# A change to a kernel

A Trainium2 kernel in raw Bass. Each change is traced through the code before it is run; then its result is given, and at the end why.

## The inputs

The reference program's inputs, by name, type and shape:

~~~text
L0_attn_x: float32 [2, 1024, 128]
L0_attn_W_qkv_v: float32 [32, 128]
L0_attn_W_qkv_u: float32 [384, 32]
L0_attn_W_o_v: float32 [32, 128]
L0_attn_W_o_u: float32 [128, 32]
L0_ffn_gate_w: float32 [128, 32]
L0_ffn_shared_gate_w: float32 [128, 256]
L0_ffn_shared_up_w: float32 [128, 256]
L0_ffn_shared_down_w: float32 [256, 128]
L0_ffn_routed_gate_w: float32 [32, 128, 256]
L0_ffn_routed_up_w: float32 [32, 128, 256]
L0_ffn_routed_down_w: float32 [32, 256, 128]
~~~

## The kernel

This version passes the check below. Parts that the changes do not touch are left out, as marked.

~~~python
from contextlib import ExitStack
import concourse.bass as bass
from concourse import mybir
F32 = mybir.dt.float32
BF16 = mybir.dt.bfloat16
I32 = mybir.dt.int32
U32 = mybir.dt.uint32
ALU = mybir.AluOpType
ACT = mybir.ActivationFunctionType
AX_X = mybir.AxisListType.X
P = 128
BANK = 512
TILES = 16
QUADS = TILES // 4
TOKENS = TILES * P
EXPERTS = 32
INNER = 256
WROW = 3 * INNER
PAGE = P // 2
TURNS = EXPERTS
SLOTS = 2 * TURNS * PAGE
assert (TOKENS - 1) // PAGE <= TURNS
ROW = P + 4
BLANKS = 4
BATCH_TILES = TILES // 2
NOWHERE = 4 * TOKENS
EPS = 1e-5
SH_AHEAD = (3, 4)
RSQRT_SEED = 0x5F3759DF
TWO_BF16_ONES = 0x3F803F80
NEWTON_STEPS = 3
HEADS = 16
HD = 8
SEQ = 1024
GH = 4
GROUPS = 2 * HEADS // GH
UNITS = 2 * GROUPS
CHUNKS = SEQ // P
QW = 512
PARTS = 2
WEIGHED = QW // PARTS
STEPS = CHUNKS * GH
AHEAD = 8
MBLOCKS = GH * QW // P
STACKS = GROUPS // 2
Q_OF_K = (3, 2, 1)
QK_ROWS = sum(Q_OF_K) * HD
M_ROWS = 3
HALF = P // 2
SCALE = float(HD) ** -0.5
HEAD_OF_STEP = (2, 3, 0, 1)
GROUP_OF = [u // 2 for u in range(UNITS // 2)] + [STACKS + u % STACKS for u in range(UNITS // 2)]
HALF_OF = [u % 2 for u in range(UNITS // 2)] + [u // STACKS for u in range(UNITS // 2)]
QUAD_OF = [2 * (g // STACKS) + half for g, half in zip(GROUP_OF, HALF_OF)]
UNITS_BEFORE = [max(u for u in range(UNITS) if QUAD_OF[u] == g) + 1 for g in range(QUADS)]
FIRST_TILES = 4 * (QUADS - 1)
TILES_OF = ((0, TILES // 2), (TILES // 2, TILES), (0, FIRST_TILES), (FIRST_TILES, TILES))
def max_block(s):
    low_high, pair_of_tile, tile = s % 2, s // 2 % 2, s // 4
    return 2 * low_high + pair_of_tile, tile
def blocks_beside(u, c):
    at = [MBLOCKS * (u + 1) + AHEAD + 2 * c + i for i in range(2)]
    return [j for j in at if j < MBLOCKS * UNITS]
SCORE_BANKS = (4, 5, 7)
LATE_BANKS = (4, 5, 7, 3)
M_LATE, O_LATE = 2, 0
O_CHUNK, M_CHUNK = 2, 5
def head_of(u, c, k):
    return (HEAD_OF_STEP if blocks_beside(u, c) else (2, 0, 3, 1))[k]
def bank_users():
    users, core, late = [(("m", 0), SCORE_BANKS[0])], 1, 0
    for u in range(UNITS):
        for c in range(CHUNKS):
            for k in range(GH):
                if blocks_beside(u, c):
                    users.append((("score", STEPS * u + GH * c + k), SCORE_BANKS[core % 3]))
                    core += 1
                else:
                    users.append((("score", STEPS * u + GH * c + k), LATE_BANKS[late % 4]))
                    late += 1
            if c == O_CHUNK and u:
                users.append((("o", u - 1), O_LATE if u == UNITS - 1 else SCORE_BANKS[core % 3]))
                core += 1
            if c == M_CHUNK and u + 1 < UNITS:
                users.append((("m", u + 1), M_LATE if u == UNITS - 2 else SCORE_BANKS[core % 3]))
                core += 1
    return users + [(("o", UNITS - 1), SCORE_BANKS[0])]
BANK_OF, USER_BEFORE, last_user = {}, {}, {}
for user, at in bank_users():
    BANK_OF[user] = at
    USER_BEFORE[user] = last_user.get(at)
    last_user[at] = user
class Tally:
    def __init__(self, sem):
        self.sem, self.base, self.n = sem, 0, 0
    def done(self, ins):
        ins.then_inc(self.sem, 1)
        self.n += 1
        return self.base + self.n
def ring_signals(n, j, r):
    tiles_per_ffn = len(range(r % 4, TURNS, 4))
    return 16 * n * tiles_per_ffn + 4 * (j - r % 4)
def at_least(eng, sem, value):
    if not isinstance(value, int) or value > 0:
        eng.wait_ge(sem, value)
def build(nc, x_in, w_qkv_v, w_qkv_ut, w_o_v, w_o_ut, gate_w, sh_gate, sh_up, sh_down, r_gate, r_up, r_down, out):
    def quad_rows(rows, g):
        part = rows[g // 2 * BATCH_TILES * P:(g // 2 + 1) * BATCH_TILES * P, :].rearrange("(p t) h -> p t h", t=BATCH_TILES)
        return part[:, 4 * (g % 2):4 * (g % 2) + 4, :]
    x_rows = x_in.rearrange("b s h -> (b s) h")
    out_rows = out.rearrange("b s h -> (b s) h")
    with ExitStack() as ctx:
        def sb(name, shape, dt=F32):
            return ctx.enter_context(nc.sbuf_tensor(name, shape, dt))
        def sem(name):
            return ctx.enter_context(nc.semaphore(name))
        rows_dram = [nc.dram_tensor(f"rows{n}", (SLOTS, ROW), F32, kind="Internal").ap() for n in range(2)]
        y_dram = [nc.dram_tensor(f"y{n}", (TOKENS, P), F32, kind="Internal").ap() for n in range(2)]
        q_dram = nc.dram_tensor("q_parts", (3, P, 2 * SEQ), BF16, kind="Internal").ap()
        k_dram = nc.dram_tensor("k_parts", (3, 2 * P, SEQ), BF16, kind="Internal").ap()
        pair = [ctx.enter_context(nc.psum_tensor(f"pair{i}", [P, 2 * BANK], F32)) for i in range(2)]
        bank = [pair[i // 2][:, i % 2 * BANK:(i % 2 + 1) * BANK] for i in range(4)]
        bank += [ctx.enter_context(nc.psum_tensor(f"bank{i}", [P, BANK], F32))[:, :] for i in range(4, 8)]
        w_exp = sb("w_exp", [P, EXPERTS * WROW])
        w_sh = sb("w_sh", [P, WROW])
        gate_sb = sb("gate_sb", [P, EXPERTS])
        wv_sb = sb("wv_sb", [32, P])
        wut_sb = sb("wut_sb", [32, 3 * P])
        wov_sb = sb("wov_sb", [32, P])
        wout_sb = sb("wout_sb", [32, P])
        w_qkv = sb("w_qkv", [P, 3 * P])
        w_out = sb("w_out", [P, P])
        xres = sb("xres", [P, TILES, P])
        xn = sb("xn", [P, TILES, ROW])
        xnT = sb("xnT", [P, TOKENS])
        identf = sb("identf", [P, P])
        identb = sb("identb", [P, P], BF16)
        before = sb("before", [P, P], BF16)
        onesb = sb("onesb", [P, P], BF16)
        iota_i = sb("iota_i", [P, EXPERTS], I32)
        rev = sb("rev", [P, EXPERTS])
        slot_tile_i = sb("slot_tile_i", [P, 1], I32)
        slot_tile = sb("slot_tile", [P, 1])
        zeros = sb("zeros", [P, EXPERTS + 1])
        empty_row = sb("empty_row", [P, ROW])
        stats = sb("stats", [P, TILES, 6])
        mv = sb("mv", [P, TILES, 2])
        var = sb("var", [P, TILES])
        seed = sb("seed", [P, TILES], I32)
        rstd = sb("rstd", [P, TILES])
        newton = sb("newton", [P, TILES])
        shift = sb("shift", [P, TILES])
        top = sb("top", [P, TILES])
        rtop = sb("rtop", [P, TILES])
        escore = sb("escore", [P, TILES])
        score = sb("score", [P, TILES])
        count_i = sb("count_i", [P, EXPERTS], I32)
        spare_to = sb("spare_to", [P, 2 * EXPERTS + 1])
        spare_at = sb("spare_at", [P, EXPERTS])
        first_slot = sb("first_slot", [P, TILES])
        base_e = sb("base_e", [P, EXPERTS])
        full_to = sb("full_to", [P, EXPERTS])
        count_2 = sb("count_2", [P, EXPERTS], I32)
        more_i = sb("more_i", [P, EXPERTS + 1], I32)
        spare_2 = sb("spare_2", [P, EXPERTS])
        base_2 = sb("base_2", [P, EXPERTS])
        below = sb("below", [P, 2 * EXPERTS])
        eid = sb("eid", [P, 1])
        eid_wrap = sb("eid_wrap", [P, 1])
        slot_f = sb("slot_f", [P, TILES])
        slot_i = sb("slot_i", [P, TILES], I32)
        woff = sb("woff", [1, P], I32)
        xe = [sb(f"xe{i}", [P, ROW]) for i in range(4)]
        xeT = [sb(f"xeT{i}", [P, P]) for i in range(2)]
        yb = [sb(f"yb{i}", [P, P]) for i in range(4)]
        slot_token = sb("slot_token", [P, 8], I32)
        arena = sb("arena", [P, 8 * BANK])
        silu_sb = [arena[:, i * BANK:(i + 1) * BANK] for i in range(2)]
        h_sh = [[arena[:, (2 + 2 * i + c) * BANK:(3 + 2 * i + c) * BANK] for c in range(2)] for i in range(2)]
        h_sb = [arena[:, 6 * BANK + i * INNER:6 * BANK + (i + 1) * INNER] for i in range(2)]
        hT_sb = [arena[:, 7 * BANK + i * INNER:7 * BANK + (i + 1) * INNER] for i in range(2)]
        part_sb = [arena[:, i * 768:(i + 1) * 768].bitcast(BF16).rearrange("p (c t) -> p c t", c=3) for i in range(4)]
        rest_sb = [arena[:, (6 + i) * BANK:(7 + i) * BANK] for i in range(2)]
        prob = [arena[:, i * BANK:(i + 1) * BANK] for i in range(8)]
        arena2 = sb("arena2", [P, 2, CHUNKS, GH, 32])
        flat2 = arena2[:, :, :, :, :].rearrange("p a c h d -> p (a c h d)")
        by_tile = lambda a: a.rearrange("p (t e) -> p t e", e=EXPERTS)
        v_grp = [arena2[:, i] for i in range(2)]
        v_all = sb("v_all", [P, GROUPS, CHUNKS * GH * (HD + 1)])
        v_all5 = v_all[:, :, :].rearrange("p g (c h d) -> p g c h d", c=CHUNKS, h=GH)
        q_stack = [sb(f"q_stack{i}", [P, 2, 2, QW], BF16) for i in range(STACKS)]
        k_stack = [sb(f"k_stack{i}", [P, 2, SEQ], BF16) for i in range(STACKS)]
        blank_rows = q_stack[2][:, :, :, :].rearrange("p a l t -> p (a l t)").bitcast(F32)[:, 0:BLANKS * ROW]
        y_part = lambda i: q_stack[i][:, :, :, :].rearrange("p a l t -> p (a l t)").bitcast(F32)
        y_back = [y_part(3 * (g // 2))[:, g % 2 * BANK:(g % 2 + 1) * BANK].rearrange("p (t h) -> p t h", h=P) for g in range(QUADS)]
        late = [q_stack[i][:, :, :, :].rearrange("p a l t -> p (a l t)").bitcast(F32) for i in range(2)]
        hit = [by_tile(flat2[:, 0:512]), by_tile(late[0][:, 0:512])]
        cand = [by_tile(flat2[:, 512:1024]), by_tile(late[0][:, 512:1024])]
        place = [by_tile(flat2[:, 1024:1536]), by_tile(late[1][:, 0:512])]
        onehot = [flat2[:, 1536:1792].bitcast(BF16), late[1][:, 512:768].bitcast(BF16)]
        rowmax = [sb(f"rowmax{i}", [P, MBLOCKS]) for i in range(2)]
        mrest = sb("mrest", [P, MBLOCKS])
        mpart = sb("mpart", [P, P], BF16)
        mT = sb("mT", [3 * MBLOCKS, P], BF16)
        oT = sb("oT", [P, QW])
        rden = sb("rden", [P, 4, GH])
        x_loaded = [sem(f"x_loaded{g}") for g in range(QUADS)]
        small_loaded = sem("small_loaded")
        experts_loaded = sem("experts_loaded")
        consts_ready = sem("consts_ready")
        stacks_cleared = sem("stacks_cleared")
        prefilled = [sem(f"prefilled{n}") for n in range(2)]
        weights_ps = sem("weights_ps")
        weights_sb = sem("weights_sb")
        dve_own = sem("dve_own")
        pool_own = sem("pool_own")
        rstd_ready = sem("rstd_ready")
        xn_ready = sem("xn_ready")
        xn_act_ready = sem("xn_act_ready")
        out_ready = sem("out_ready")
        xnT_ps = sem("xnT_ps")
        xnT_ready = sem("xnT_ready")
        logits_ready = sem("logits_ready")
        top_ready = sem("top_ready")
        escore_ready = sem("escore_ready")
        score_ready = sem("score_ready")
        rows_weighed = sem("rows_weighed")
        onehot_ready = sem("onehot_ready")
        ranks_ready = sem("ranks_ready")
        eid_ready = sem("eid_ready")
        eid_row = sem("eid_row")
        woff_ready = sem("woff_ready")
        slots_ready = sem("slots_ready")
        scattered = sem("scattered")
        shg_ps = sem("shg_ps")
        shsilu_sb = sem("shsilu_sb")
        shh_sb = sem("shh_sb")
        shy_ps = sem("shy_ps")
        shy_added = sem("shy_added")
        xe_loaded = [sem(f"xe_loaded{i}") for i in range(4)]
        xeT_ps = sem("xeT_ps")
        xeT_sb = sem("xeT_sb")
        gu_ps = sem("gu_ps")
        silu_done = sem("silu_done")
        h_done = sem("h_done")
        hT_ps = sem("hT_ps")
        hT_done = sem("hT_done")
        y_ps = sem("y_ps")
        y_done = sem("y_done")
        ids_done = sem("ids_done")
        y_stored = [sem(f"y_stored{i}") for i in range(4)]
        stores_begun = sem("stores_begun")
        y_loaded = [sem(f"y_loaded{g}") for g in range(QUADS)]
        qk_ps = sem("qk_ps")
        part0_sb = sem("part0_sb")
        rest_ready = sem("rest_ready")
        rest_pool_ready = sem("rest_pool_ready")
        part1_sb = sem("part1_sb")
        part2_sb = sem("part2_sb")
        parts_stored = [sem(f"parts_stored{i}") for i in range(4)]
        v_ps = sem("v_ps")
        v_sb = sem("v_sb")
        v_act_sb = sem("v_act_sb")
        stack_loaded = [sem(f"stack_loaded{i}") for i in range(STACKS)]
        vgrp_ready = sem("vgrp_ready")
        smax_ps = sem("smax_ps")
        smax_read = sem("smax_read")
        mparts_ready = sem("mparts_ready")
        mT_ps = sem("mT_ps")
        mT_ready = sem("mT_ready")
        m_loaded = [sem(f"m_loaded{i}") for i in range(2)]
        score_ps = sem("score_ps")
        prob_ready = sem("prob_ready")
        pv_done = sem("pv_done")
        oT_ready = sem("oT_ready")
        o_ps = sem("o_ps")
        o_normed = sem("o_normed")
        yT_ps = sem("yT_ps")
        yT_ready = sem("yT_ready")
        proj_ps = sem("proj_ps")
        proj_added = sem("proj_added")
        stored = sem("stored")
        xn_tile = lambda t: xn[:, t, 0:P]
        quad = lambda g: slice(4 * g, 4 * g + 4)
        part_stores = lambda i: 1 if i // 2 % 2 else 3
        sh_bank = lambda n, c, part: bank[(((5, 6), (0, 1)), ((5, 7), (6, 4)))[n][c][part]]
        shy_bank = lambda n, q: (bank[7], bank[0])[n] if q < SH_AHEAD[n] else bank[q]
        eid_row_at = (bank[3][0:1, 2 * P:3 * P], bank[3][0:1, 2 * P:3 * P])
        ranks_area = (bank[3], bank[2], bank[0], bank[3])
        logits_bank = (bank[2], bank[7], bank[2], bank[2])
        ranks_at = [ranks_area[k][:, 0:EXPERTS * (last - first)] for k, (first, last) in enumerate(TILES_OF)]
        counts_at = [bank[4][:, 0:EXPERTS]] + [ranks_area[k][:, EXPERTS * (last - first):EXPERTS * (last - first + 1)]
                                              for k, (first, last) in enumerate(TILES_OF) if k]
        ring_bank = lambda kind, i: bank[BANK_OF[kind, i]]
        m_of_heads = lambda a: a.rearrange("p (a j) -> p a j", a=2)
        mpart_of = lambda c: mpart[:, 0:3 * MBLOCKS].rearrange("p (a c j) -> p a c j", a=2, c=3)[:, :, c, :]
        v_bank = lambda i: bank[(2, 3, 6, 7)[i]]
        values_src = lambda i: v_bank(i).rearrange("p (c g h d) -> p g c h d", c=4, g=HEADS // GH, h=GH)
        values_dst = lambda i, g: v_all5[:, i // 2 * GH + g, 4 * (i % 2):4 * (i % 2) + 4, :, 0:HD]
        block = ctx.enter_context(nc.Block())
        @block.sync
        def _(sp):
            for g in range(QUADS):
                sp.dma_start(xres[:, quad(g), :], quad_rows(x_rows, g)).then_inc(x_loaded[g], 16)
            for dst, src in ((gate_sb[:, :], gate_w), (w_sh[:, 0:INNER], sh_gate), (w_sh[:, INNER:2 * INNER], sh_up),
                             (w_sh[:, 2 * INNER:].rearrange("p (c h) -> p c h", c=2), sh_down.rearrange("(c p) h -> p c h", p=P)),
                             (wv_sb[:, :], w_qkv_v), (wut_sb[:, :], w_qkv_ut), (wov_sb[:, :], w_o_v), (wout_sb[:, :], w_o_ut)):
                sp.dma_start(dst, src).then_inc(small_loaded, 16)
            sp.wait_ge(consts_ready, 1)
            sp.dma_start(rows_dram[0].rearrange("(p j k) r -> p j (k r)", p=P, k=BLANKS),
                         blank_rows.unsqueeze(1).broadcast_to([P, SLOTS // P // BLANKS, BLANKS * ROW])).then_inc(prefilled[0], 16)
            w3 = w_exp[:, :].rearrange("p (e w) -> p e w", w=WROW)
            step = EXPERTS // 4
            for e in range(0, EXPERTS, step):
                sp.dma_start(w3[:, e:e + step, 0:INNER], r_gate[e:e + step].rearrange("e h i -> h e i")).then_inc(experts_loaded, 16)
                sp.dma_start(w3[:, e:e + step, INNER:2 * INNER], r_up[e:e + step].rearrange("e h i -> h e i")).then_inc(experts_loaded, 16)
                sp.dma_start(w3[:, e:e + step, 2 * INNER:],
                             r_down[e:e + step].rearrange("e (p c) h -> p e (c h)", c=2)).then_inc(experts_loaded, 16)
            def ffn(n):
                sp.wait_ge(scattered, 16 * TILES * (n + 1))
                def clear(j):
                    sp.dma_start(rows_dram[1][bass.ds(j * P, P), :], empty_row[:, :]).then_inc(prefilled[1], 16)
                def load(j, r):
                    at_least(sp, xeT_ps, n * TURNS + j - 3)
                    at_least(sp, ids_done, n * TURNS + j - 3)
                    sp.dma_start(xe[r][:, :], rows_dram[n].rearrange("(s q) r -> s q r", s=2)[:, bass.ds(j * PAGE, PAGE), :]).then_inc(xe_loaded[r], 16)
                for r in range(4):
                    load(r, r)
                if n == 0:
                    for r in range(4):
                        clear(r)
                with sp.Fori(1, TURNS // 4) as k:
                    for r in range(4):
                        load(4 * k + r, r)
                        if n == 0:
                            clear(4 * k + r)
                for i in range(4):
                    sp.wait_ge(y_stored[i], ring_signals(n + 1, i, i))
                for g in range(QUADS):
                    sp.dma_start(y_back[g], quad_rows(y_dram[n], g)).then_inc(y_loaded[g], 16)
            def attention():
                def store_parts(i):
                    b, half = i // 4, i % 2
                    sp.wait_ge(part2_sb, i + 1)
                    if i // 2 % 2:
                        sp.dma_start(k_dram[:, b * P:(b + 1) * P, half * QW:(half + 1) * QW].rearrange("c p t -> p c t"),
                                     part_sb[i % 4]).then_inc(parts_stored[i % 4], 16)
                    else:
                        for c in range(3):
                            dst = q_dram[c, b * HALF:(b + 1) * HALF, half * 2 * QW:(half + 1) * 2 * QW]
                            sp.dma_start(dst.rearrange("r (h t) -> r h t", t=QW), part_sb[i % 4][:, c, :])\
                                .then_inc(parts_stored[i % 4], 16)
                def load_stacks(g):
                    r = g % STACKS
                    for a in range(2):
                        row = HALF * a
                        for part, n in enumerate(Q_OF_K):
                            rows = slice(row, row + n * HD)
                            row += n * HD
                            q = q_dram[0:n, (2 * g + a) * HD:(2 * g + a + 1) * HD, :]
                            k = k_dram[part, (2 * g + a) * 2 * HD:(2 * g + a + 1) * 2 * HD, :].rearrange("(d l) t -> d (l t)", l=2)
                            sp.dma_start(q_stack[r][rows, :, :, :].rearrange("p a l t -> p (a l t)"), q.rearrange("n d t -> d n t"))\
                                .then_inc(stack_loaded[r], 16)
                            sp.dma_start(k_stack[r][rows, :, :].rearrange("p l t -> p (l t)"),
                                         k.unsqueeze(1).broadcast_to([HD, n, 2 * SEQ])).then_inc(stack_loaded[r], 16)
                def load_m(u):
                    r, half = GROUP_OF[u] % STACKS, HALF_OF[u]
                    sp.wait_ge(mT_ready, u + 1)
                    for a in range(2):
                        row = HALF * a + QK_ROWS
                        dst = q_stack[r][row:row + M_ROWS, half, :, :].rearrange("o l t -> o (l t)")
                        src = mT[a * 3 * MBLOCKS // 2:(a + 1) * 3 * MBLOCKS // 2, :]
                        sp.dma_start(dst, src).then_inc(m_loaded[u % 2], 16)
                for i in range(4):
                    store_parts(i)
                sp.wait_ge(stacks_cleared, 1)
                for i in range(4):
                    sp.wait_ge(parts_stored[i], 16 * part_stores(i))
                load_stacks(0)
                load_stacks(1)
                for i in range(4, 8):
                    store_parts(i)
                load_stacks(2)
                load_m(0)
                load_stacks(3)
                for i in range(4):
                    sp.wait_ge(parts_stored[i], 32 * part_stores(i))
                for u in range(1, UNITS):
                    load_m(u)
                    done = (u - 1) // 2
                    if u % 2 and 1 <= done <= STACKS:
                        sp.wait_ge(pv_done, CHUNKS * 2 * done)
                        load_stacks(STACKS + done - 1)
            ffn(0)
            attention()
            ffn(1)
            for g in range(QUADS):
                sp.wait_ge(out_ready, g + 1)
                sp.dma_start(quad_rows(out_rows, g), xres[:, quad(g), :]).then_inc(stored, 16)
            sp.wait_ge(stored, 16 * QUADS)
        @block.gpsimd
        def _(pool):
            own = Tally(pool_own)
            blanks = blank_rows.rearrange("p (k r) -> p k r", r=ROW)
            nc.gpsimd.memset(blanks[:, :, 0:P], 0.0)
            nc.gpsimd.memset(blanks[:, :, P:ROW].bitcast(I32), NOWHERE).then_inc(consts_ready, 1)
            nc.gpsimd.memset(empty_row[:, 0:P], 0.0)
            nc.gpsimd.memset(empty_row[:, P:ROW].bitcast(I32), NOWHERE)
            nc.gpsimd.memset(identf[:, :], 0.0)
            nc.gpsimd.memset(identb[:, :], 0.0)
            nc.gpsimd.memset(before[:, :], 1.0)
            nc.gpsimd.memset(onesb[:, :], 1.0)
            nc.gpsimd.memset(zeros[:, :], 0.0)
            nc.gpsimd.memset(spare_to[:, 0:1], 0.0)
            nc.gpsimd.iota(xn[:, :, P:ROW].bitcast(I32), pattern=[[BATCH_TILES * P, 2], [1, BATCH_TILES], [0, 4]],
                           base=0, channel_multiplier=BATCH_TILES)
            nc.gpsimd.iota(slot_tile_i[:, :], pattern=[[0, 1]], base=0, channel_multiplier=PAGE)
            w = own.done(nc.gpsimd.iota(iota_i[:, :], pattern=[[-1, EXPERTS]], base=EXPERTS, channel_multiplier=0))
            pool.wait_ge(pool_own, w)
            nc.gpsimd.affine_select(out=identf[:, :], in_=identf[:, :], compare_op=ALU.not_equal, fill=1.0,
                                    base=0, pattern=[[-1, P]], channel_multiplier=1)
            nc.gpsimd.affine_select(out=identb[:, :], in_=identb[:, :], compare_op=ALU.not_equal, fill=1.0,
                                    base=0, pattern=[[-1, P]], channel_multiplier=1)
            nc.gpsimd.affine_select(out=before[:, :], in_=before[:, :], compare_op=ALU.is_gt, fill=0.0,
                                    base=0, pattern=[[1, P]], channel_multiplier=-1)
            nc.gpsimd.tensor_copy(slot_tile[:, :], slot_tile_i[:, :])
            nc.gpsimd.tensor_copy(rev[:, :], iota_i[:, :]).then_inc(consts_ready, 1)
            def clear_stacks():
                pool.wait_ge(pool_own, own.done(nc.gpsimd.memset(v_all[:, :, :], 1.0)))
                for i in range(STACKS):
                    for top in (HALF // 2, HALF + HALF // 2):
                        w = own.done(nc.gpsimd.memset(k_stack[i][top:top + HALF // 2, :, :].bitcast(I32), TWO_BF16_ONES))
                        pool.wait_ge(pool_own, w)
                pool.sem_inc(stacks_cleared, 1)
            def ffn(n):
                pool.wait_ge(prefilled[n], 16 * (1, TURNS)[n])
                for t in range(TILES):
                    if t % 4 == 0:
                        pool.wait_ge(slots_ready, n * QUADS + t // 4 + 1)
                        if n == 0:
                            pool.wait_ge(rows_weighed, t // 8 + 1)
                    nc.gpsimd.indirect_dma_start(
                        rows_dram[n], bass.IndirectOffsetOnAxis(slot_i[:, t:t + 1].bitcast(U32), 0),
                        xn[:, t, :], None).then_inc(scattered, 16)
                if n == 0:
                    clear_stacks()
                def store(j, r):
                    pool.wait_ge(y_done, n * TURNS + j + 1)
                    pool.sem_inc(stores_begun, 1)
                    nc.gpsimd.indirect_dma_start(
                        y_dram[n], bass.IndirectOffsetOnAxis(slot_token[:, r:r + 1].bitcast(U32), 0),
                        yb[r % 4][:, :], None, bounds_check=TOKENS - 1, oob_is_err=False).then_inc(y_stored[r % 4], 16)
                with pool.Fori(0, TURNS // 8) as k:
                    for r in range(8):
                        store(8 * k + r, r)
            def attention():
                pool.wait_ge(xn_ready, QUADS + 1)
                nc.gpsimd.memset(mpart[:, :], 0.0)
                for i in range(2):
                    last = nc.gpsimd.memset(arena2[:, i], 0.0)
                pool.wait_ge(pool_own, own.done(last))
                def values(u):
                    src = v_all[:, GROUP_OF[u], :].rearrange("p (c h d) -> p c h d", c=CHUNKS, h=GH)
                    nc.gpsimd.tensor_copy(v_grp[u % 2][:, :, :, 0:HD + 1], src).then_inc(vgrp_ready, 1)
                def m_parts(u):
                    pool.wait_ge(smax_read, MBLOCKS * (u + 1))
                    at_least(pool, mT_ps, u)
                    m = m_of_heads(rowmax[u % 2][:, :])
                    rest = m_of_heads(mrest[:, :])
                    zero = m_of_heads(zeros[:, 0:MBLOCKS])
                    pool.wait_ge(pool_own, own.done(nc.gpsimd.tensor_tensor(mpart_of(0), zero, m, ALU.subtract)))
                    pool.wait_ge(pool_own, own.done(nc.gpsimd.tensor_tensor(rest, m, mpart_of(0), ALU.add)))
                    pool.wait_ge(pool_own, own.done(nc.gpsimd.tensor_tensor(mpart_of(1), zero, rest, ALU.subtract)))
                    pool.wait_ge(pool_own, own.done(nc.gpsimd.tensor_tensor(rest, rest, mpart_of(1), ALU.add)))
                    nc.gpsimd.tensor_tensor(mpart_of(2), zero, rest, ALU.subtract).then_inc(mparts_ready, 1)
                def rest(i):
                    pool.wait_ge(part0_sb, i + 1)
                    nc.gpsimd.tensor_tensor(rest_sb[i % 2], rest_sb[i % 2], part_sb[i % 4][:, 0, :],
                                            ALU.subtract).then_inc(rest_pool_ready, 1)
                def part2(i):
                    pool.wait_ge(part1_sb, i + 1)
                    nc.gpsimd.tensor_tensor(part_sb[i % 4][:, 2, :], rest_sb[i % 2], part_sb[i % 4][:, 1, :],
                                            ALU.subtract).then_inc(part2_sb, 1)
                for i in range(4):
                    part2(i)
                pool.wait_ge(v_sb, 2)
                values(0)
                values(1)
                for i in (4, 6):
                    rest(i)
                    rest(i + 1)
                    part2(i)
                    part2(i + 1)
                m_parts(0)
                pool.wait_ge(v_act_sb, 2)
                for u in range(1, UNITS):
                    m_parts(u)
                    if u + 1 < UNITS:
                        pool.wait_ge(pv_done, CHUNKS * u)
                        values(u + 1)
            ffn(0)
            attention()
            ffn(1)
        @block.scalar
        def _(act):
            def xnT_out(use, g, b):
                act.wait_ge(xnT_ps, use * QUADS + g + 1)
                nc.scalar.activation(xnT[:, g * BANK:(g + 1) * BANK], b, ACT.Copy).then_inc(xnT_ready, 1)
            def transposed(use, first=0, last=QUADS):
                act.wait_ge(rstd_ready, (1 + first // 2, 3 + first // 2, 5)[use])
                for g in range(first, last + 1):
                    if g < last:
                        t = 4 * g + 3
                        nc.scalar.activation(xn_tile(t), xres[:, t, :], ACT.Identity, scale=rstd[:, t:t + 1],
                                             bias=shift[:, t:t + 1]).then_inc(xn_act_ready, 1)
                    if g > first:
                        xnT_out(use, g - 1, bank[(g - 1) % 2])
            def score_exp(k):
                first, last = TILES_OF[k]
                act.wait_ge(top_ready, k + 1)
                nc.scalar.activation(escore[:, first:last], top[:, first:last], ACT.Exp, scale=-1.0).then_inc(escore_ready, 1)
            def weigh_rows(k):
                act.wait_ge(score_ready, k + 1)
                for t in range(*TILES_OF[k]):
                    ins = nc.scalar.activation(xn_tile(t), xn_tile(t), ACT.Copy, scale=score[:, t:t + 1])
                ins.then_inc(rows_weighed, 1)
            def sh_silu(n, i):
                act.wait_ge(shg_ps, 8 * n + i + 1)
                at_least(act, shh_sb, 8 * n + i - 1)
                nc.scalar.activation(silu_sb[i % 2], sh_bank(n, i % 2, 0), ACT.Silu).then_inc(shsilu_sb, 1)
            def sh_late(n):
                for i in range(2 * SH_AHEAD[n], 2 * QUADS):
                    sh_silu(n, i)
            def ffn(n):
                if n == 0:
                    transposed(0, 0, 2)
                    score_exp(0)
                    weigh_rows(0)
                    transposed(0, 2, 4)
                    score_exp(1)
                    sh_silu(0, 0)
                    sh_silu(0, 1)
                    weigh_rows(1)
                else:
                    for i in range(3):
                        sh_silu(1, i)
                    transposed(2, QUADS - 1)
                    sh_silu(1, 3)
                    score_exp(3)
                for i in range(2 * n + 2, 2 * SH_AHEAD[n]):
                    sh_silu(n, i)
                base = n * TURNS
                def x_out(j, r):
                    act.wait_ge(xeT_ps, base + j + 1)
                    at_least(act, gu_ps, base + j - 1)
                    nc.scalar.activation(xeT[r % 2][:, :], bank[5 + r % 2][:, 0:P], ACT.Copy).then_inc(xeT_sb, 1)
                def silu(j, r):
                    act.wait_ge(gu_ps, base + j + 1)
                    at_least(act, h_done, base + j - 1)
                    nc.scalar.activation(silu_sb[r % 2][:, 0:INNER], bank[r % 2][:, 0:INNER], ACT.Silu).then_inc(silu_done, 1)
                def y_out(j, r):
                    act.wait_ge(y_ps, base + j + 1)
                    at_least(act, y_stored[r % 4], ring_signals(n, j, r))
                    nc.scalar.activation(yb[r % 4][:, :], bank[(4, 7)[r % 2]][:, 0:P], ACT.Copy).then_inc(y_done, 1)
                act.wait_ge(shh_sb, 8 * n + 2 * SH_AHEAD[n])
                x_out(0, 0)
                def turn(j, r):
                    if not isinstance(j, int) or j + 1 < TURNS:
                        x_out(j + 1, r + 1)
                    silu(j, r)
                    if not isinstance(j, int) or j >= 3:
                        y_out(j - 3, r + 5)
                for j in range(8):
                    turn(j, j)
                with act.Fori(1, TURNS // 8 - 1) as k:
                    for r in range(8):
                        turn(8 * k + r, r)
                for j in range(TURNS - 8, TURNS):
                    turn(j, j)
                for j in range(TURNS - 3, TURNS):
                    y_out(j, j)
            def attention():
                act.wait_ge(weights_ps, 1)
                for part in range(2):
                    nc.scalar.activation(w_qkv[:, part * P:(part + 1) * P].rearrange("p (g d l) -> p g l d", g=HEADS // 2, l=2),
                                         bank[7][:, part * P:(part + 1) * P].rearrange("p (g l d) -> p g l d", l=2, d=HD), ACT.Copy)
                nc.scalar.activation(w_qkv[:, 2 * P:3 * P], bank[7][:, 2 * P:3 * P], ACT.Copy)
                nc.scalar.activation(w_out[:, :], bank[7][:, 3 * P:4 * P], ACT.Copy).then_inc(weights_sb, 1)
                sh_late(0)
                transposed(1, 0, 2)
                def part0(i):
                    act.wait_ge(qk_ps, i + 1)
                    if i >= 4:
                        act.wait_ge(parts_stored[i % 4], 16 * part_stores(i))
                        act.wait_ge(part2_sb, i - 1)
                        nc.scalar.activation(rest_sb[i % 2], bank[4 + i % 4][:, :], ACT.Copy)
                    nc.scalar.activation(part_sb[i % 4][:, 0, :], bank[4 + i % 4][:, :], ACT.Copy).then_inc(part0_sb, 1)
                def part1(i):
                    if i < 4:
                        act.wait_ge(rest_ready, i + 1)
                    else:
                        act.wait_ge(rest_pool_ready, i - 3)
                    nc.scalar.activation(part_sb[i % 4][:, 1, :], rest_sb[i % 2], ACT.Copy).then_inc(part1_sb, 1)
                part0(0)
# ... lines 605 to 621 left out
                def m_out(u):
                    act.wait_ge(mT_ps, u + 1)
                    at_least(act, m_loaded[(u - 1) % 2], 32 * ((u + 1) // 2))
                    nc.scalar.activation(mT[:, :], ring_bank("m", u)[0:3 * MBLOCKS, 0:P // 2].bitcast(BF16), ACT.Copy).then_inc(mT_ready, 1)
                def yT_out(g):
                    act.wait_ge(yT_ps, g + 1)
                    nc.scalar.activation(xnT[:, g * BANK:(g + 1) * BANK], bank[1], ACT.Copy).then_inc(yT_ready, 1)
# ... lines 629 to 643 left out
                def sums_out(u):
                    act.wait_ge(pv_done, CHUNKS * (u + 1))
                    at_least(act, o_ps, u)
                    nc.scalar.activation(oT[:, :], bank[6], ACT.Copy).then_inc(oT_ready, 1)
# ... lines 648 to 653 left out
                sums_out(UNITS - 1)
                nc.scalar.activation(escore[:, FIRST_TILES:TILES], top[:, FIRST_TILES:TILES], ACT.Silu)
                yT_out(QUADS - 1)
            ffn(0)
# ... lines 658 to 660 left out
        def _(dve):
            own = Tally(dve_own)
            def after(ins):
                dve.wait_ge(dve_own, own.done(ins))
            def add_projection(g):
                rows = xres[:, quad(g), :]
                dve.wait_ge(proj_ps, g + 1)
                return nc.vector.tensor_tensor(rows, rows, bank[0].rearrange("p (t h) -> p t h", h=P), ALU.add)\
                    .then_inc(proj_added, 1)
            def statistics(first, last):
                for t in range(4 * first, 4 * last):
                    ins = nc.vector.bn_stats(stats[:, t, :], xres[:, t, :])
                after(ins)
                for t in range(4 * first, 4 * last):
                    ins = nc.vector.bn_aggr(mv[:, t, :], stats[:, t, :])
                after(ins)
            def inverse_std(first, last):
                tiles = slice(4 * first, 4 * last)
                v, r, h = var[:, tiles], rstd[:, tiles], newton[:, tiles]
                after(nc.vector.tensor_scalar(v, mv[:, tiles, 1], EPS, None, ALU.add))
                after(nc.vector.tensor_scalar(seed[:, tiles], v.bitcast(I32), 1, None, ALU.logical_shift_right))
                after(nc.vector.tensor_scalar(r.bitcast(I32), seed[:, tiles], -1.0, float(RSQRT_SEED), ALU.mult, ALU.add))
                for _ in range(NEWTON_STEPS):
# ... lines 684 to 686 left out
            def rows(g, n):
                for t in range(4 * g, 4 * g + n):
                    ins = nc.vector.tensor_scalar(xn_tile(t), xres[:, t, :], mv[:, t, 0:1], rstd[:, t:t + 1],
                                                  ALU.subtract, ALU.mult)
                ins.then_inc(xn_ready, 1)
            def normalize(use, first=0, last=QUADS):
                if use:
                    for g in range(first, last):
                        x = xres[:, quad(g), :]
                        dve.wait_ge(y_loaded[g], 16 * ((use + 1) // 2))
                        dve.wait_ge(shy_added, 2 * (use - 1) + g + 1)
                        ins = nc.vector.scalar_tensor_tensor(out=x, in0=y_back[g], scalar=0.5, in1=x,
                                                             op0=ALU.mult, op1=ALU.add)
                        if use == 3:
                            ins.then_inc(out_ready, 1)
                    if use == 3:
                        return
                    after(ins)
# ... lines 705 to 708 left out
            def input_statistics(first, last):
                for g in range(first, last):
                    dve.wait_ge(x_loaded[g], 16)
                    statistics(g, g + 1)
            def scaled_rows(first, last):
                inverse_std(first, last)
                tiles = slice(4 * first, 4 * last)
                nc.vector.scalar_tensor_tensor(out=shift[:, tiles], in0=mv[:, tiles, 0], scalar=-1.0, in1=rstd[:, tiles],
                                               op0=ALU.mult, op1=ALU.mult).then_inc(rstd_ready, 1)
                for g in range(first, last):
                    rows(g, 3)
            def sh_product(n, i):
                dve.wait_ge(shsilu_sb, 8 * n + i + 1)
                at_least(dve, shy_ps, 4 * n + i // 2 - 1)
                nc.vector.tensor_tensor(h_sh[i // 2 % 2][i % 2], sh_bank(n, i % 2, 1), silu_sb[i % 2], ALU.mult).then_inc(shh_sb, 1)
            def sh_add(n, q):
                dve.wait_ge(shy_ps, 4 * n + q + 1)
                nc.vector.scalar_tensor_tensor(out=xres[:, quad(q), :], in0=shy_bank(n, q).rearrange("p (t h) -> p t h", h=P),
                                               scalar=0.5, in1=xres[:, quad(q), :], op0=ALU.mult, op1=ALU.add)\
                    .then_inc(shy_added, 1)
            def tops(k):
                tiles = slice(*TILES_OF[k])
                if k == 2:
                    dve.wait_ge(pv_done, CHUNKS * (UNITS - 2))
                dve.wait_ge(logits_ready, k + 1)
                nc.vector.tensor_reduce(top[:, tiles], by_tile(logits_bank[k])[:, tiles], AX_X, ALU.max).then_inc(top_ready, 1)
# ... lines 735 to 745 left out
            def chances(k):
                tiles = slice(*TILES_OF[k])
                dve.wait_ge(escore_ready, k + 1)
                after(nc.vector.tensor_scalar(escore[:, tiles], escore[:, tiles], 1.0, None, ALU.add))
                ins = nc.vector.reciprocal(score[:, tiles], escore[:, tiles])
                if k < 2:
                    ins.then_inc(score_ready, 1)
                else:
                    after(ins)
            def weigh_rows(k):
                first, last = TILES_OF[k]
                x = xn[:, first:last, 0:P]
                after(nc.vector.tensor_tensor(x, x, score[:, first:last].unsqueeze(2).broadcast_to([P, last - first, P]), ALU.mult))
                first_slots(k)
            def first_slots(k):
                first, last = TILES_OF[k]
                after(nc.vector.tensor_scalar(first_slot[:, first:last], rtop[:, first:last], float(-PAGE), float(SLOTS),
                                              ALU.mult, ALU.add))
            def spare_pages(k):
                after(nc.vector.tensor_scalar(spare_at[:, :], rev[:, :], float(PAGE), float(-SLOTS - PAGE), ALU.mult, ALU.add))
                dve.wait_ge(ranks_ready, k + 1)
                after(nc.vector.tensor_scalar(count_i[:, :], counts_at[k], -1.0, 0.0, ALU.add, ALU.max))
                after(nc.vector.tensor_scalar(count_i[:, :], count_i[:, :], 6, 6, ALU.logical_shift_right, ALU.logical_shift_left))
                after(nc.vector.tensor_tensor_scan(spare_to[:, 1:EXPERTS + 1], count_i[:, :], zeros[:, 0:EXPERTS], 0.0, ALU.add, ALU.add))
                after(nc.vector.tensor_tensor(base_e[:, :], spare_to[:, 0:EXPERTS], spare_at[:, :], ALU.add))
            def used_pages():
                nc.vector.tensor_scalar(full_to[:, :], count_i[:, :], float(PAGE), None, ALU.add)
                nc.vector.tensor_copy(more_i[:, 0:1], spare_to[:, EXPERTS:EXPERTS + 1])
                after(nc.vector.tensor_tensor(spare_2[:, :], spare_at[:, :], count_i[:, :], ALU.subtract))
                after(nc.vector.tensor_tensor(spare_2[:, :], spare_2[:, :], base_e[:, :], ALU.subtract))
            def more_pages(k):
                dve.wait_ge(ranks_ready, k + 1)
                after(nc.vector.tensor_scalar(count_2[:, :], counts_at[k], -1.0, 0.0, ALU.add, ALU.max))
                after(nc.vector.tensor_scalar(count_2[:, :], count_2[:, :], 6, 6, ALU.logical_shift_right, ALU.logical_shift_left))
                after(nc.vector.tensor_tensor(more_i[:, 1:EXPERTS + 1], count_2[:, :], count_i[:, :], ALU.subtract))
                after(nc.vector.tensor_tensor_scan(spare_to[:, EXPERTS:2 * EXPERTS + 1], more_i[:, :], zeros[:, :], 0.0, ALU.add, ALU.add))
                after(nc.vector.tensor_tensor(base_2[:, :], spare_to[:, EXPERTS:2 * EXPERTS], spare_2[:, :], ALU.add))
# ... lines 783 to 798 left out
            def page_owners(n):
                regions = 2 * EXPERTS
                after(nc.vector.tensor_scalar(below[:, :], spare_to[:, 1:regions + 1], slot_tile[:, 0:1], None, ALU.is_le))
                after(nc.vector.tensor_reduce(eid[:, :], below[:, :], AX_X, ALU.add))
                after(nc.vector.tensor_scalar(eid[:, :], eid[:, :], float(regions - 1), float(WROW), ALU.min, ALU.mult))
                after(nc.vector.tensor_scalar(eid_wrap[:, :], eid[:, :], float(EXPERTS * WROW), float(-EXPERTS * WROW),
                                              ALU.is_ge, ALU.mult))
                nc.vector.tensor_tensor(eid[:, :], eid[:, :], eid_wrap[:, :], ALU.add).then_inc(eid_ready, 1)
# ... lines 807 to 863 left out
                def hT_out(j, r):
                    dve.wait_ge(hT_ps, base + j + 1)
                    at_least(dve, y_ps, base + j - 1)
                    nc.vector.tensor_copy(hT_sb[r % 2], bank[2 + r % 2][:, 0:INNER]).then_inc(hT_done, 1)
                def product(j, r):
                    dve.wait_ge(silu_done, base + j + 1)
                    at_least(dve, hT_ps, base + j - 1)
                    by_pair = lambda a: a.rearrange("p (i c) -> p i c", c=2)
                    nc.vector.tensor_tensor(h_sb[r % 2].rearrange("p (c i) -> p i c", c=2), by_pair(bank[r % 2][:, INNER:2 * INNER]),
                                            by_pair(silu_sb[r % 2][:, 0:INNER]), ALU.mult).then_inc(h_done, 1)
                def ids(j, r):
                    dve.wait_ge(xe_loaded[r % 4], ring_signals(n, j, r) + 16)
                    at_least(dve, y_stored[r % 4], ring_signals(n, j, r) - 16)
                    nc.vector.tensor_copy(slot_token[:, r % 8:r % 8 + 1], xe[r % 4][:, P:P + 1].bitcast(I32)).then_inc(ids_done, 1)
                def turn(j, r):
                    product(j, r)
                    if not isinstance(j, int) or j >= 2:
                        hT_out(j - 2, r)
                    if not isinstance(j, int) or j + 1 < TURNS:
                        ids(j + 1, r + 1)
# ... lines 884 to 893 left out
            def attention():
# ... lines 895 to 912 left out
                def row_max(j):
                    u, (h, t) = j // MBLOCKS, max_block(j % MBLOCKS)
                    dve.wait_ge(smax_ps, j + 1)
                    at_least(dve, mparts_ready, u - 1)
                    m = 4 * h + t
                    nc.vector.tensor_reduce(rowmax[u % 2][:, m:m + 1], pair[j % 2][:, :], AX_X, ALU.max).then_inc(smax_read, 1)
                def store_norm(u):
# ... lines 920 to 923 left out
                    at = g % STACKS * GH * HD
                    dst = xn[:, t0:t0 + 4, at:at + GH * HD].rearrange("p t (h d) -> p t h d", d=HD)
                    nc.vector.tensor_tensor(dst, o[:, :, :, 0:HD], rden[:, :, :].unsqueeze(3).broadcast_to([P, 4, GH, HD]),
                                            ALU.mult).then_inc(o_normed, 1)
                def unit(u):
                    for c in range(CHUNKS):
                        blocks = blocks_beside(u, c)
                        for j in blocks:
                            row_max(j)
                        if c == O_CHUNK and 0 < u < UNITS - 1:
                            store_norm(u - 1)
                def residual(g):
                    add_projection(g)
                    dve.wait_ge(proj_added, g + 1)
                    statistics(g, g + 1)
# ... lines 939 to 942 left out
                def yT_out(g):
                    dve.wait_ge(yT_ps, g + 1)
                    nc.vector.tensor_copy(xnT[:, g * BANK:(g + 1) * BANK], bank[1]).then_inc(yT_ready, 1)
                def xnT_out(g):
                    dve.wait_ge(xnT_ps, 2 * QUADS + g + 1)
                    nc.vector.tensor_copy(xnT[:, g * BANK:(g + 1) * BANK], bank[1]).then_inc(xnT_ready, 1)
# ... lines 949 to 975 left out
        def _(pe):
            pe.wait_ge(consts_ready, 2)
            def transpose_rows(use, g, b):
                pe.wait_ge(xn_ready, use * QUADS + g + 1)
                if use < 2:
                    pe.wait_ge(xn_act_ready, use * QUADS + g + 1)
                elif g == QUADS - 1:
                    pe.wait_ge(xn_act_ready, 2 * QUADS + 1)
# ... lines 984 to 986 left out
            def logits(n, g):
# ... lines 988 to 990 left out
                for t in range(4 * g, 4 * g + 4):
                    ins = nc.tensor.matmul(logits_bank[2 * n + g // 2][:, t * EXPERTS:(t + 1) * EXPERTS], xnT[:, t * P:(t + 1) * P], gate_sb[:, :],
                                           start=True, stop=True)
                if 4 * g + 4 in (TILES_OF[2 * n][1], TILES):
                    ins.then_inc(logits_ready, 1)
            def ranks(k):
# ... lines 997 to 1058 left out
            def sh_late(n):
                pe.wait_ge(y_done, TURNS * (n + 1))
                for i in range(2 * SH_AHEAD[n], 2 * QUADS):
                    sh_up(n, i)
                for q in range(SH_AHEAD[n], QUADS):
                    sh_down(n, q)
            def ffn(n):
                def page_owners():
                    pe.wait_ge(eid_ready, n + 1)
                    nc.tensor.matmul(eid_row_at[n], eid[:, :], identf[:, :], start=True, stop=True).then_inc(eid_row, 1)
                if n == 0:
                    def rows_and_logits(first, last):
                        for g in range(first, last):
                            at_least(pe, xnT_ready, g - 1)
                            transpose_rows(0, g, bank[g % 2])
                        for g in range(first, last):
                            logits(0, g)
# ... lines 1076 to 1113 left out
                def x_transpose(j, r):
                    pe.wait_ge(xe_loaded[r % 4], ring_signals(n, j, r) + 16)
                    at_least(pe, xeT_sb, base + j - 1)
                    nc.tensor.transpose(bank[5 + r % 2][:, 0:P], xe[r % 4][:, 0:P], identf[:, :]).then_inc(xeT_ps, 1)
                def weights_of(j, count):
                    _, starts = nc.values_load_multi_w_load_instructions(
                        woff[0:1, bass.ds(j, count)], engines=(mybir.EngineType.PE,), min_val=0, max_val=(EXPERTS - 1) * WROW,
                        skip_runtime_bounds_check_because="VectorE takes the minimum of the expert's number and the last one's")
                    return starts
                def gate_up(j, r, e):
                    pe.wait_ge(xeT_sb, base + j + 1)
                    at_least(pe, h_done, base + j - 1)
                    nc.tensor.matmul(bank[r % 2][0:PAGE, :], xeT[r % 2][:, 0:PAGE], w_exp[:, bass.ds(e, 2 * INNER)],
                                     start=True, stop=True)
                    nc.tensor.matmul(bank[r % 2][PAGE:P, :], xeT[r % 2][:, PAGE:P], w_exp[:, j * WROW:j * WROW + 2 * INNER],
                                     start=True, stop=True).then_inc(gu_ps, 1)
                def h_transpose(j, r):
                    pe.wait_ge(h_done, base + j + 1)
                    at_least(pe, hT_done, base + j - 1)
                    for c in range(2):
                        ins = nc.tensor.transpose(bank[2 + r % 2][:, c * P:(c + 1) * P], h_sb[r % 2][:, c * P:(c + 1) * P], identf[:, :])
                    ins.then_inc(hT_ps, 1)
# ... lines 1136 to 1160 left out
                for j in range(7):
                    turn(j, e[j - 3] if j >= 3 else None, e[j + 1])
                for first in range(8, TURNS, 8):
                    e = weights_of(first - 4, 12)
# ... lines 1165 to 1170 left out
            def attention():
# ... lines 1172 to 1175 left out
                def sequence_rows(b):
                    for g in (2 * b, 2 * b + 1):
                        at_least(pe, xnT_ready, QUADS + g - 1)
                        transpose_rows(1, g, bank[g % 2])
                def project_qk(i):
                    b, qk, half = i // 4, i // 2 % 2, i % 2
                    pe.wait_ge(xnT_ready, QUADS + 2 * b + half + 1)
                    at_least(pe, rest_ready, i - 3)
                    nc.tensor.matmul(bank[4 + i % 4][:, :], w_qkv[:, qk * P:(qk + 1) * P],
                                     xnT[:, (2 * b + half) * BANK:(2 * b + half + 1) * BANK], start=True, stop=True).then_inc(qk_ps, 1)
                def project_v(i):
                    for c in range(4):
                        t = 4 * i + c
                        ins = nc.tensor.matmul(v_bank(i)[:, c * P:(c + 1) * P], xnT[:, t * P:(t + 1) * P],
                                               w_qkv[:, 2 * P:3 * P], start=True, stop=True)
                    ins.then_inc(v_ps, 1)
# ... lines 1192 to 1203 left out
                def bank_free(kind, i):
                    if USER_BEFORE[kind, i] is None:
                        if kind == "o":
                            pe.wait_ge(proj_added, QUADS - 1)
# ... lines 1208 to 1249 left out
                def o_transpose(u):
                    pe.wait_ge(oT_ready, u + 1)
                    bank_free("o", u)
                    for t in range(4):
                        ins = nc.tensor.transpose(ring_bank("o", u)[:, t * P:(t + 1) * P], oT[:, t * P:(t + 1) * P], identf[:, :])
                    ins.then_inc(o_ps, 1)
                def m_transpose(u):
                    pe.wait_ge(mparts_ready, u + 1)
                    bank_free("m", u)
                    nc.tensor.transpose(ring_bank("m", u)[:, 0:P // 2].bitcast(BF16), mpart[:, :], identb[:, :]).then_inc(mT_ps, 1)
                def next_norm(g):
                    at_least(pe, yT_ready, QUADS - 1)
                    at_least(pe, xnT_ready, 2 * QUADS + g)
                    transpose_rows(2, g, bank[1])
                def next_logits(g):
                    pe.wait_ge(mT_ready, UNITS)
                    logits(1, g)
# ... lines 1267 to 1312 left out
_ORDER = ["x", "w_qkv_v", "w_qkv_ut", "w_o_v", "w_o_ut", "gate_w", "sh_gate", "sh_up", "sh_down", "r_gate", "r_up", "r_down"]
def kernel(L0_attn_x, L0_attn_W_qkv_v, L0_attn_W_qkv_u, L0_attn_W_o_v, L0_attn_W_o_u, L0_ffn_gate_w,
# ... lines 1315 to 1324 left out
    for name, a in zip(_ORDER, arrays):
        a = np.ascontiguousarray(a)
        given[f"in_{name}"] = a
        args.append(nc.dram_tensor(f"in_{name}", a.shape, mybir.dt.from_np(a.dtype), kind="ExternalInput").ap())
    out = nc.dram_tensor("out", given["in_x"].shape, F32, kind="ExternalOutput").ap()
# ... lines 1330 to 1332 left out
~~~

## The check

Each version is built for the chip and then run in the instruction-level simulator with its race detector on. The run must end, and the outputs must be finite and agree with the reference within bounds. A version can fail by a data race, a semaphore race, a deadlock, NaN or inf, wrong values, a read of memory that it has not written, or a refusal by the build. The simulator fills memory that was never written with NaN and refuses most reads of bytes that still belong to an earlier tile.

## Change 1, to the kernel above

~~~diff
--- before.py
+++ after.py
@@ -24,6 +24,7 @@
 BLANKS = 4
 BATCH_TILES = TILES // 2
 NOWHERE = 4 * TOKENS
+IN_FLIGHT = 3
 EPS = 1e-5
 SH_AHEAD = (3, 4)
 RSQRT_SEED = 0x5F3759DF
@@ -439,6 +440,8 @@
                         pool.wait_ge(slots_ready, n * QUADS + t // 4 + 1)
                         if n == 0:
                             pool.wait_ge(rows_weighed, t // 8 + 1)
+                    if t >= IN_FLIGHT:
+                        pool.wait_ge(scattered, 16 * (n * TILES + t - IN_FLIGHT + 1))
                     nc.gpsimd.indirect_dma_start(
                         rows_dram[n], bass.IndirectOffsetOnAxis(slot_i[:, t:t + 1].bitcast(U32), 0),
                         xn[:, t, :], None).then_inc(scattered, 16)
~~~

### Trace

1. Hunk 1 adds the Python constant `IN_FLIGHT = 3`. Hunk 2 adds, in gpsimd `ffn(n)`, before each scatter with t >= 3, `pool.wait_ge(scattered, 16 * (n * TILES + t - IN_FLIGHT + 1))`. It touches the semaphore `scattered` only. No buffer, bank, shape or index changes.

2. Name check. `IN_FLIGHT` is defined at module level among integers, before `build` runs. The printed lines hold no other use of that name. The wait value is a Python integer, because `for t in range(TILES)` is unrolled and `n` is 0 or 1. The build has nothing to refuse in this, as `wait_ge` with an integer is used throughout.

3. Who increments `scattered`? The only printed increment is `xn[:, t, :], None).then_inc(scattered, 16)`, 16 scatters per `ffn`. Before the change the printed reader is sync: `sp.wait_ge(scattered, 16 * TILES * (n + 1))`, that is 256 for n=0 and 512 for n=1. Each of these is the total of everything issued up to then, so it can be met only when every scatter has fully landed.

4. Values by hand for n=0. At t=0, 1, 2 there is no new wait. t=3 waits for 16, t=4 for 32, t=8 for 96, t=15 for 208. Before t=3 the scatters 0, 1, 2 have been issued, 48 increments in all. Before t=15 the scatters 0 to 14 are issued, 240 in all. Every threshold is at most what has been issued.

5. Values for n=1. At t=3 the value is 16 * (16 + 3 - 3 + 1) = 272, with 256 + 48 = 304 issued. At t=15 it is 16 * 29 = 464, with 496 issued. The base is consistent across the two passes.

6. Can this deadlock? Each wait is on DMAs already issued by the same queue, and these depend on nothing issued later. At t=4 the waits on `slots_ready` and `rows_weighed` come first and do not depend on later scatters. No cycle arises.

7. Does the wait disturb data? It only delays the scatters. The rows written are those named by `slot_i`, the sources `xn[:, t, :]` are as before, and sync still waits for the full total before it loads `rows_dram[n]`. No new access to memory exists, so values and memory ordering stay as they were.

8. Can different increments meet the new wait? At t=3 the threshold is 16, meant as "scatter 0 has landed". Nothing orders scatters 0, 1 and 2 against each other: no wait on `scattered` precedes t=3, and `slots_ready` and `rows_weighed` say nothing of DMA completion. Each scatter brings its 16 in parts. The Trainium skill's page on DMA states that the increments come from engines which finish independently. It adds that when two DMAs in flight share one semaphore, a wait meant for the earlier can pass through completions of the later.

9. Does one issuing queue close this? The same page says completion is not in order per issuing engine and that two DMAs through one engine are not ordered for writes. The value 16 could therefore be reached by scatter 1 or 2, or by a mixture of all three. Issue order on the gpsimd queue gives no completion order, so this stays open.

10. Middle trip. At t=8 the threshold is 96, with scatters 0 to 7 issued (128). The earlier wait at t=7 for 80 guarantees only a count, not which scatters completed. Thus 96 may be met with scatter 5 unfinished and 6 or 7 partly counted. The same holds at t=15 (208 of 240) and in n=1 (272 of 304).

11. Comparison with other rings. `y_stored[r % 4]` and `xe_loaded[r]` use one semaphore per slot. In `ids` and `y_out` the count waited for on a slot precedes that slot's next issue. `prefilled[1]` is shared by 32 DMAs, yet its wait is `16 * (1, TURNS)[n]`, the full total. The new wait asks for a partial sum over several DMAs in flight, which neither pattern does.

12. Omitted lines. Some parts of `ffn` on other engines are left out, but the scatter loop in gpsimd is wholly printed, so the finding does not rest on them.

13. Weighing. Space, legality, values, deadlock and memory races close. The ambiguous wait remains: it is present structurally on every schedule, first at t=3 of `ffn(0)`, where 16 can be met by increments of three unordered scatters. The data would stay right, but the race detector is expected to report the semaphore. The residual doubt is whether it treats same-queue DMAs as ordered.

Verdict before the run: it fails with a semaphore race (chance of passing: 14 in 100).

### Result

The version failed with a semaphore race.

~~~text
SemaphoreRace: Pool (I-489) waits for semaphore $131 scattered >= 16, which can be met by Pool (I-480) (incremented it to 16) and also by Pool (I-486) (incremented it to 48): on hardware the wait may pass after either.
~~~

## Trying a fix

Steps 8 to 10 found it: the wait for `scattered >= 16` can be met by Pool I-480 or I-486, two scatters in flight together. The repair must count every scatter issued; waiting at each third tile does so, and keeps `scattered` one semaphore with sync's totals intact.

~~~diff
--- before.py
+++ after.py
@@ -441,6 +441,6 @@
                         if n == 0:
                             pool.wait_ge(rows_weighed, t // 8 + 1)
-                    if t >= IN_FLIGHT:
-                        pool.wait_ge(scattered, 16 * (n * TILES + t - IN_FLIGHT + 1))
+                    if t and t % IN_FLIGHT == 0:
+                        pool.wait_ge(scattered, 16 * (n * TILES + t))
                     nc.gpsimd.indirect_dma_start(
                         rows_dram[n], bass.IndirectOffsetOnAxis(slot_i[:, t:t + 1].bitcast(U32), 0),
~~~

The waits stand at t = 3, 6, 9, 12 and 15, for 48 to 240 in the first pass and 304 to 496 in the second. Each equals everything issued, so no subset meets it, and later increments follow the wait. At most three scatters stay in flight. No semaphore, buffer or cycle is added. The small risk is an unprinted user of `scattered` or a second fault hidden by the first. Chance of passing: 95 in 100.

The patched version passed the check.

The run confirms that the check accepts the patched version; it was not run on a chip. The patch cures the fault for the check but adds more order than a bound of three needs: each third tile waits for all three earlier scatters, so the sliding overlap is given up. "The repair must count every scatter issued" is too strong, since one semaphore per scatter in flight would also name the one that landed.

## Why change 1 failed

A wait for a count is exact when every other increment is ordered after the wait or after the increments that it counted. The Trainium skill's DMA page gives the hazard of two DMAs in flight on one semaphore. Before the change only sync's full totals, 256 and 512, were awaited. By the code, a chip's data would not be harmed: the early wait guards no buffer, and only the bound of three would be inexact (not run).

On a chip. Only the checker objects to this; by the code and the pages no harm to the result on a chip follows (not run).

The trace in hindsight. Step 8 decided it, with step 9 closing the escape through the issuing queue; both hold. The recounted thresholds of steps 4, 5 and 10 agree: 96 of 128 at t=8, 208 of 240 at t=15, 272 of 304 and 464 of 496 in the second pass. The result settles the doubt left in step 13 for this wait: the race detector does not treat the increments of these scatters, unordered on one semaphore, as landing in order because they share the Pool queue. Step 7, that the wait only delays the scatters and no data changes, agrees with the code. The finding did not rest on left-out lines; step 6's remark that `slots_ready` does not depend on later scatters does, as its increment is not printed.

To carry over. When a throttle on DMAs in flight is added over one shared semaphore, check whether a DMA that the wait does not count can supply the awaited count. It cannot where its increments are ordered after the wait, or after the increments that the wait counts; waiting for the full total of everything issued before the wait, or giving each slot in flight its own semaphore, are two ways to get this.
